# A change to a kernel

A Trainium2 kernel in Tile. Each change is traced through the code before it is run; then its result is given, and at the end why.

## The inputs

The reference program's inputs, by name, type and shape:

~~~text
x: float32 [64, 32, 256]
ctx_1024: float32 [64, 257, 256]
L0_xattn_Wq: float32 [256, 256]
L0_xattn_bq: float32 [256]
L0_xattn_Wk: float32 [256, 256]
L0_xattn_bk: float32 [256]
L0_xattn_Wv: float32 [256, 256]
L0_xattn_bv: float32 [256]
L0_xattn_Wo: float32 [256, 256]
L0_xattn_bo: float32 [256]
L0_attn_Wqkv: float32 [256, 768]
L0_attn_bqkv: float32 [768]
L0_attn_Wout: float32 [256, 256]
L0_attn_bout: float32 [256]
L0_attn_Wgate: float32 [256, 256]
L0_attn_bgate: float32 [256]
L0_attn_pos_bias: float32 [40, 16]
L0_ffn_w_gate: float32 [768, 256]
L0_ffn_w_up: float32 [768, 256]
L0_ffn_w_down: float32 [256, 768]
L1_xattn_Wq: float32 [256, 256]
L1_xattn_bq: float32 [256]
L1_xattn_Wk: float32 [256, 256]
L1_xattn_bk: float32 [256]
L1_xattn_Wv: float32 [256, 256]
L1_xattn_bv: float32 [256]
L1_xattn_Wo: float32 [256, 256]
L1_xattn_bo: float32 [256]
L1_attn_Wqkv: float32 [256, 768]
L1_attn_bqkv: float32 [768]
L1_attn_W1p: float32 [256, 64]
L1_attn_W2p: float32 [256, 64]
L1_attn_plucker_scale: float32 [16]
L1_attn_Wout: float32 [256, 256]
L1_attn_bout: float32 [256]
L1_ffn_w1_w: float32 [1024, 256]
L1_ffn_w1_s: float32 [1024]
L1_ffn_w2_w: float32 [1024, 256]
L1_ffn_w2_s: float32 [1024]
L1_ffn_h1_w: float32 [1024, 1024]
L1_ffn_h1_s: float32 [1024]
L1_ffn_h2_w: float32 [1024, 1024]
L1_ffn_h2_s: float32 [1024]
L1_ffn_w3_w: float32 [256, 1024]
L1_ffn_w3_s: float32 [256]
~~~

## The kernel

This version passes the check below. Parts that the changes do not touch are left out, as marked.

~~~python
from contextlib import ExitStack
import numpy as np
import concourse.bass as bass
import concourse.tile as tile
from concourse import bass_isa, mybir
from concourse._compat import with_exitstack
from concourse.masks import make_identity
F32 = mybir.dt.float32
AF = mybir.ActivationFunctionType
ALU = mybir.AluOpType
AX = mybir.AxisListType
PSUM = bass.MemoryType.PSUM
B, L, D, S = 64, 32, 256, 257
H, HD = 16, 16
NT = B * L
P = 128
NTILE = NT // P
NST = NTILE // 4
ST = 4 * P
CH = 86
F0 = 768
F1 = 1024
# ... lines 23 to 26 left out
_COLS = {}
_n = 0
for _name, _w in (
    ("x0_bq", 2), ("x0_bk", 2), ("a0_bq", 2), ("a0_bk", 2), ("a0_bg", 2),
    ("x1_bq", 2), ("x1_bk", 2), ("a1_bq", 2), ("a1_bk", 2), ("plk", 1),
    ("w1_s", 8), ("w2_s", 8), ("h1_s", 8), ("h2_s", 8),
):
    _COLS[_name] = (_n, _n + _w)
    _n += _w
NCOL = _n
_ROWS = {n: i for i, n in enumerate(
    ("x0_bv", "x0_bo", "a0_bv", "a0_bo", "x1_bv", "x1_bo", "a1_bv", "a1_bo", "w3_s"))}
NROW = len(_ROWS)
M_H8, M_H16, M_CAUSAL, M_BATCH, M_J = 0, 8, 24, 56, 60
NMASK = M_J + 96
def bc(ap, axis, n):
    a = ap.unsqueeze(axis)
    shape = list(a.shape)
    shape[axis] = n
    return a.to_broadcast(shape)
@with_exitstack
def tile_perceiver(ctx: ExitStack, tc: tile.TileContext, d: dict, out: bass.AP):
# ... lines 49 to 62 stand in the diff
        nc.sync.dma_start(x[:, 4 * st : 4 * st + 4, :], x_view[:, 4 * st : 4 * st + 4, :])
    cols = const.tile([P, NCOL], F32, tag="cols", name="cols")
    nc.scalar.dma_start(cols, d["cols"])
    masks = const.tile([P, NMASK], F32, tag="masks", name="masks")
    nc.scalar.dma_start(masks, d["masks"])
    rows = const.tile([P, NROW, D], F32, tag="rows", name="rows")
    nc.scalar.dma_start(
        rows.rearrange("p r e -> p (r e)"), d["rows"].partition_broadcast(P)
    )
    posb = const.tile([P, H, L], F32, tag="posb", name="posb")
    nc.scalar.dma_start(posb.rearrange("p h s -> p (h s)"), d["posb"])
    ident = const.tile([P, P], F32, tag="ident", name="ident")
    make_identity(nc, ident)
    eps = const.tile([P, 1], F32, tag="eps", name="eps")
    nc.gpsimd.memset(eps, EPS)
    def col(name, i=0):
        a = _COLS[name][0] + i
        return cols[:, a : a + 1]
    def row(name):
        return rows[:, _ROWS[name], :]
    h8 = masks[:, M_H8 : M_H8 + 8]
    h16 = masks[:96, M_H16 : M_H16 + 16]
# ... lines 85 to 92 stand in the diff
    def load_w(pool, name, n, kt=2):
        w = pool.tile([P, kt, n], F32, tag=name, name=name)
        nc.sync.dma_start(w, d[name].rearrange("(k p) n -> p k n", p=P))
        return w
    def ln_stats(t0, n, tag):
        st6 = small.tile([P, n, 6], F32, tag=f"st6{tag}", name="st6", bufs=1)
        mv = small.tile([P, n, 2], F32, tag=f"mv{tag}", name="mv", bufs=2)
        for i in range(n):
            nc.vector.bn_stats(st6[:, i, :], x[:, t0 + i, :])
            nc.vector.bn_aggr(mv[:, i, :], st6[:, i, :])
        std = small.tile([P, n], F32, tag=f"std{tag}", name="std", bufs=1)
        nc.scalar.activation(std, mv[:, :, 1], AF.Sqrt, bias=eps)
        rstd = small.tile([P, n], F32, tag=f"rstd{tag}", name="rstd", bufs=2)
        nc.vector.reciprocal(rstd, std)
        return mv, rstd
    def ln_transposed(pool, t0, stats, i0, dst):
# ... lines 109 to 122 stand in the diff
                )
            nc.scalar.copy(dst[:, k, :], pt)
    def proj_T(w, c0, src, i):
        pm = mm_bank(i)
        for k in range(2):
            nc.tensor.matmul(
                pm, lhsT=w[:, k, c0 : c0 + P], rhs=src[:, k, :], start=(k == 0), stop=(k == 1)
            )
        return pm
    def proj_qk(pool, w, c0, src, bias, tag):
        o = pool.tile([P, 2, ST], F32, tag=tag, name=tag, bufs=2)
        for m in range(2):
# ... lines 135 to 152 stand in the diff
        qb = pool.tile([P, 2, 4, 8, L], F32, tag=tag, name=tag, bufs=2)
        for m in range(2):
            nc.vector.tensor_tensor(
                qb[:, m],
                bc(aT[:, m, i * P : (i + 1) * P].rearrange("p (b l) -> p b l", b=4), 2, 8),
                bc(bc(h8, 1, 4), 3, L),
# ... lines 159 to 193 stand in the diff
        on = pool.tile([P, H, HD], F32, tag="on", name="on", bufs=2)
# ... lines 195 to 201 stand in the diff
                on.rearrange("p h e -> p (h e)")[:, k * P : (k + 1) * P],
                ident,
            )
        oT = pool.tile([P, 2, P], F32, tag="oT", name="oT", bufs=2)
        pt2 = pt[:, : 2 * P].rearrange("p (k n) -> p k n", k=2)
        if gate is None:
            nc.scalar.copy(oT, pt2)
# ... lines 209 to 243 stand in the diff
                if next(gen, going) is going:
# ... lines 245 to 256 stand in the diff
    def add_row(st, name):
# ... lines 258 to 271 stand in the diff
        nc.sync.dma_start(cT[:, :, :ST], c_view[:, :, :ST])
        x0_wq = load_w(wp, "x0_wq", D)
        x0_wv = load_w(wp, "x0_wv", D)
        x0_wo = load_w(wp, "x0_wo", D)
        for st in range(1, NST):
            nc.sync.dma_start(cT[:, :, st * ST : (st + 1) * ST], c_view[:, :, st * ST : (st + 1) * ST])
# ... lines 278 to 329 stand in the diff
        wdnT = wp.tile([P, NF, D], F32, tag="wdnT", name="wdnT")
        def round_(t):
            nc.vector.tensor_scalar(t, t, MAGIC, MAGIC, ALU.add, ALU.subtract)
        with tc.tile_pool(name="deq", bufs=1) as pool:
            for name, dst, no, ni in (
                ("f0_up", wupT, F0, D), ("f0_gt", wgtT, F0, D), ("f0_dn", wdnT, D, F0),
            ):
                a = no // P
                w = pool.tile([P, a, ni], F32, tag="w", name="w", bufs=2)
                nc.sync.dma_start(w, d[name].rearrange("(a p) i -> p a i", p=P))
                nb = a * ni // 32
                wb = w.rearrange("p a (n e) -> p (a n) e", e=32)
                s = pool.tile([P, nb], F32, tag="s", name="s", bufs=2)
                nc.vector.tensor_reduce(s, wb, AX.X, ALU.max, apply_absolute_value=True)
                nc.vector.tensor_scalar(s, s, 1.0 / 7.0, 1e-12, ALU.mult, ALU.max)
                rs = pool.tile([P, nb], F32, tag="rs", name="rs", bufs=2)
                nc.vector.reciprocal(rs, s)
                nc.vector.tensor_tensor(wb, wb, bc(rs, 2, 32), ALU.mult)
                round_(wb)
# ... lines 349 to 355 stand in the diff
                            pt[:, n * P : (n + 1) * P], w[:, j, k * P : (k + 1) * P], ident
                        )
                    nc.scalar.copy(dst[:, k, j0 * P : (j0 + 2) * P], pt[:, : 2 * P])
        with tc.tile_pool(name="f0", bufs=1) as pool:
            def scale_of(mx, tag):
                m1 = small.tile([P, 1], F32, tag="m1", name="m1")
                nc.vector.tensor_reduce(m1, mx, AX.X, ALU.max)
                m2 = small.tile([P, 1], F32, tag="m2", name="m2")
                nc.gpsimd.partition_all_reduce(m2, m1, P, bass_isa.ReduceOp.max)
                s = small.tile([P, 1], F32, tag=f"s{tag}", name="s", bufs=1)
                nc.vector.tensor_scalar(s, m2, 1.0 / QMAX, 1e-12, ALU.mult, ALU.max)
                r = small.tile([P, 1], F32, tag=f"r{tag}", name="r", bufs=1)
                nc.vector.reciprocal(r, s)
                return s, r
            def qdq(t, sr, eng):
                s, r = sr
                eng.tensor_scalar(t, t, r, MAGIC, ALU.mult, ALU.add)
                eng.tensor_scalar(t, t, MAGIC, s, ALU.subtract, ALU.mult)
            xT = pool.tile([P, 2, NST, ST], F32, tag="xT", name="xT")
            mx = small.tile([P, 2 * NST], F32, tag="mx_x", name="mx_x", bufs=1)
            stats = ln_stats(0, NTILE, "all")
            for st in range(NST):
                ln_transposed(pool, 4 * st, stats, 4 * st, xT[:, :, st, :])
                for k in range(2):
                    nc.vector.tensor_reduce(
                        mx[:, 2 * st + k : 2 * st + k + 1], xT[:, k, st, :], AX.X, ALU.max,
                        apply_absolute_value=True,
                    )
            sr = scale_of(mx, "x")
            for st in range(NST):
                qdq(xT[:, :, st, :], sr, nc.vector)
# ... lines 387 to 389 left out
            for w, t, tag in ((wgtT, g, "g"), (wupT, u, "u")):
                mx = small.tile([P, NF], F32, tag=f"mx_{tag}", name="mx", bufs=1)
                for m in range(NF):
                    for n in range(NST):
                        pm = mm_bank(n)
                        for k in range(2):
                            nc.tensor.matmul(
                                pm, lhsT=w[:, k, m * P : (m + 1) * P], rhs=xT[:, k, n, :],
                                start=(k == 0), stop=(k == 1),
                            )
                        nc.scalar.copy(t[:, m, n * ST : (n + 1) * ST], pm)
                    nc.vector.tensor_reduce(
                        mx[:, m : m + 1], t[:, m, :], AX.X, ALU.max, apply_absolute_value=True
                    )
                srs.append(scale_of(mx, tag))
            mx = small.tile([P, NF, 2], F32, tag="mx_h", name="mx_h", bufs=1)
            HT = NT // 2
            for m in range(NF):
                for n in range(2):
# ... lines 409 to 411 left out
                    nc.scalar.activation(sg, gm, AF.Sigmoid)
                    nc.vector.tensor_scalar(sg, sg, 65536.0, 65535.0, ALU.mult, ALU.min)
                    round_(sg)
                    nc.vector.scalar_tensor_tensor(
                        gm, sg, 1.0 / 65536.0, gm, ALU.mult, ALU.mult
                    )
                    nc.vector.tensor_reduce(
                        mx[:, m, n : n + 1], gm, AX.X, ALU.max, apply_absolute_value=True
                    )
                qdq(u[:, m, :], srs[1], nc.gpsimd)
            sr = scale_of(mx.rearrange("p m n -> p (m n)"), "h")
            mx = small.tile([P, NF], F32, tag="mx_o", name="mx_o", bufs=1)
            for m in range(NF):
                qdq(g[:, m, :], sr, nc.vector)
                nc.vector.tensor_tensor(u[:, m, :], g[:, m, :], u[:, m, :], ALU.mult)
                nc.vector.tensor_reduce(
                    mx[:, m : m + 1], u[:, m, :], AX.X, ALU.max, apply_absolute_value=True
                )
            sr = scale_of(mx, "o")
# ... lines 431 to 437 stand in the diff
                            start=(m == 0), stop=(m == NF - 1),
                        )
                    nc.vector.tensor_tensor(x[:, t, :], po[:, :D], x[:, t, :], ALU.add)
    w_f1a = ctx.enter_context(tc.tile_pool(name="w_f1a", bufs=1))
    ctx_v = d["ctxT"].rearrange("(k p) b s -> p k b s", p=P)
    with tc.tile_pool(name="x1", bufs=1) as pool:
        vbs = []
        for n in range(3):
            vb = pool.tile([CH, 3, H, 17], F32, tag=f"vb{n}", name=f"vb{n}")
            nc.gpsimd.memset(vb[:, :, :, HD : HD + 1], 1.0)
            vbs.append(vb)
        cts = {}
        def load_ctx(b2):
            if b2 < B // 2:
                cts[b2] = pool.tile([P, 2, 2, S], F32, tag="ct", name="ct", bufs=4)
                for k in range(2):
                    nc.sync.dma_start(cts[b2][:, k], ctx_v[:, k, 2 * b2 : 2 * b2 + 2, :])
        for b2 in range(3):
# ... lines 456 to 469 stand in the diff
                        start=(k == 0), stop=(k == 1),
                    )
                nc.scalar.activation(kb[:, m, :], pm[:, :S], AF.Identity, bias=col("x1_bk", m))
# ... lines 473 to 479 stand in the diff
                        start=(k == 0), stop=(k == 1),
                    )
                nc.vector.tensor_tensor(
                    vb[:r, c, :, 0:HD],
                    pm[:r, :D].rearrange("p (h e) -> p h e", h=H),
                    row("x1_bv")[:r].rearrange("p (h e) -> p h e", h=H),
                    ALU.add,
# ... lines 487 to 493 stand in the diff
                    lhsT=qb[:, gr // 2, j, hs : hs + 4, :].rearrange("p h l -> p (h l)"),
                    rhs=kb[:, gr // 2, :],
                    start=True, stop=True,
                )
                nm = small.tile([P, 1], F32, tag="nm", name="nm", bufs=4)
                nc.vector.tensor_reduce(nm, ps[:, :S], AX.X, ALU.max, negate=True)
                nc.scalar.activation(pe[:, gr, :], ps[:, :S], AF.Exp, bias=nm)
            return pe, vb
        def weigh(b, pe, vb, ot):
            j = b % 4
# ... lines 504 to 510 stand in the diff
                    )
                dst = pT[:r, c].rearrange("p g n -> p (g n)")
                if c == 1:
# ... lines 514 to 520 stand in the diff
                    nc.tensor.matmul(
                        po[:, gr * 68 : (gr + 1) * 68],
                        lhsT=pT[:r, c, gr, :],
                        rhs=vb[:r, c, 4 * gr : 4 * gr + 4, :].rearrange("p h e -> p (h e)"),
                        start=(c == 0), stop=(c == 2),
                    )
            pv = po[:, : 4 * 68].rearrange("p (g h e) -> p g h e", g=4, h=4)
            for hh in range(4):
                nc.vector.tensor_copy(
                    ot[j * L : (j + 1) * L, :, hh, :], pv[hh * L : (hh + 1) * L, :, hh, :]
                )
        def close(t, ot):
            on = normalize(pool, ot.rearrange("p g h e -> p (g h) e"))
            yield
            yield from out_proj(pool, t, on, x1_wo)
        stats = ln_stats(0, NTILE, "all")
        def queries(st):
            xT = pool.tile([P, 2, ST], F32, tag="xT", name="xT", bufs=2)
            ln_transposed(pool, 4 * st, stats, 4 * st, xT)
            add_row(st, "x1_bo")
            return proj_qk(pool, x1_wq, 0, xT, "x1_bq", "qT")
        pending, closing = None, iter(())
        qT = queries(0)
        for t in range(NTILE):
            qb = spread(pool, qT, t % 4, "qb")
            ot = pool.tile([P, 4, 4, 17], F32, tag="ot", name="ot", bufs=2)
            for j in range(4):
                b = 4 * t + j
                if b % 2 == 0:
                    load_ctx(b // 2 + 3)
                pe, vb = attend(b, qb)
                next(closing, None)
                if pending is not None:
                    weigh(*pending)
                    if j == 0:
                        closing = close(t - 1, pending[3])
                pending = (b, pe, vb, ot)
            if t % 4 == 3 and t + 1 < NTILE:
                qT = queries(t // 4 + 1)
# ... lines 560 to 572 stand in the diff
                        pm[:, i * P : (i + 1) * P], lhsT=xT[:, k, i * P : (i + 1) * P],
                        rhs=a1_wp[:, k, :], start=(k == 0), stop=(k == 1),
                    )
            pm4 = pm.rearrange("p (i c) -> p i c", i=4)
            nc.scalar.copy(p1, pm4[:, :, 0:64])
            nc.scalar.copy(p2, pm4[:, :, 64:128])
            a = p1.rearrange("p i (h c) -> p (i h) c", c=4)
            b = p2.rearrange("p i (h c) -> p (i h) c", c=4)
            ln = pool.tile([P, NP, 6], F32, tag="ln", name="ln")
            tmp = pool.tile([P, NP, 6], F32, tag="lt", name="lt")
            c0 = 0
            for f in range(3):
                n = 3 - f
                fa = a[:, :, f : f + 1].to_broadcast([P, NP, n])
                fb = b[:, :, f : f + 1].to_broadcast([P, NP, n])
                sl = slice(c0, c0 + n)
                nc.vector.tensor_tensor(ln[:, :, sl], b[:, :, f + 1 : 4], fa, ALU.mult)
                nc.vector.tensor_tensor(tmp[:, :, sl], a[:, :, f + 1 : 4], fb, ALU.mult)
                c0 += n
            nc.vector.tensor_tensor(ln, ln, tmp, ALU.subtract)
            nc.vector.tensor_tensor(tmp, ln, ln, ALU.mult)
            ss = pool.tile([P, NP], F32, tag="ss", name="ss", bufs=2)
            nc.vector.tensor_reduce(ss, tmp, AX.X, ALU.add)
            nc.vector.tensor_scalar(ss, ss, 1e-24, None, ALU.max)
            nc.scalar.activation(ss, ss, AF.Sqrt)
            rn = pool.tile([P, NP], F32, tag="rn", name="rn", bufs=2)
# ... lines 599 to 637 stand in the diff
        out_v = out.rearrange("(t p) e -> p t e", p=P)
        for st in range(NST):
            xT = pool.tile([P, 2, ST], F32, tag="xT", name="xT", bufs=2)
            ln_transposed(pool, 4 * st, stats, 4 * st, xT)
            h = pool.tile([P, MF, ST], F32, tag="h", name="h")
            for m in range(MF):
                pa = proj_T(f1_w1, m * P, xT, 0)
                sl = pool.tile([P, ST], F32, tag="sl", name="sl", bufs=2)
                nc.scalar.activation(sl, pa, AF.Silu, scale=col("w1_s", m))
                pb = proj_T(f1_w2, m * P, xT, 1)
                nc.vector.scalar_tensor_tensor(
                    h[:, m, :], pb, col("w2_s", m), sl, ALU.mult, ALU.mult
                )
            for w, s, tag in ((f1_h1, "h1_s", "h1"), (f1_h2, "h2_s", "h2")):
                hn = pool.tile([P, MF, ST], F32, tag=tag, name=tag)
                for m in range(MF):
                    pm = mm_bank(m)
                    for k in range(MF):
                        nc.tensor.matmul(
                            pm, lhsT=w[:, k, m * P : (m + 1) * P], rhs=h[:, k, :],
                            start=(k == 0), stop=(k == MF - 1),
                        )
                    nc.scalar.activation(hn[:, m, :], pm, AF.Gelu, scale=col(s, m))
# ... lines 661 to 667 stand in the diff
                        start=(k == 0), stop=(k == MF - 1),
                    )
                y = pool.tile([P, D], F32, tag="y", name="y", bufs=3)
                nc.vector.tensor_tensor(y, po[:, :D], row("w3_s"), ALU.mult)
                nc.vector.tensor_tensor(y, y, x[:, t, :], ALU.add)
                nc.sync.dma_start(out_v[:, t, :], y)
def _masks():
    m = np.zeros((P, NMASK), np.float32)
    p = np.arange(P)
    m[p, M_H8 + p // HD] = 0.25
    m[p[:96], M_H16 + p[:96] // 6] = 1.0
    m[:, M_CAUSAL : M_CAUSAL + L] = np.where(np.arange(L)[None] <= (p % L)[:, None], 0.0, NEG)
    m[p, M_BATCH + p // L] = 1.0
    for c, sign in enumerate((1.0, -1.0, 1.0, 1.0, -1.0, 1.0)):
        for h in range(H):
            m[6 * h + c, M_J + 6 * h + 5 - c] = sign
    return m
def _layout(a):
    T = np.ascontiguousarray
    x0, a0, f0 = (lambda n: a["L0_xattn_" + n]), (lambda n: a["L0_attn_" + n]), (lambda n: a["L0_ffn_" + n])
    x1, a1, f1 = (lambda n: a["L1_xattn_" + n]), (lambda n: a["L1_attn_" + n]), (lambda n: a["L1_ffn_" + n])
    ctx = a["ctx_1024"]
    plk = np.zeros((P, 1), np.float32)
    plk[:96, 0] = np.repeat(a1("plucker_scale"), 6)
    parts = {
        "x0_bq": x0("bq"), "x0_bk": x0("bk"),
        "a0_bq": a0("bqkv")[:D], "a0_bk": a0("bqkv")[D : 2 * D], "a0_bg": a0("bgate"),
        "x1_bq": x1("bq"), "x1_bk": x1("bk"),
        "a1_bq": a1("bqkv")[:D], "a1_bk": a1("bqkv")[D : 2 * D],
        "w1_s": f1("w1_s"), "w2_s": f1("w2_s"), "h1_s": f1("h1_s"), "h2_s": f1("h2_s"),
    }
    cols = [plk if n == "plk" else parts[n].reshape(-1, P).T for n in _COLS]
    rows = {
        "x0_bv": x0("bv"), "x0_bo": x0("bo"), "a0_bv": a0("bqkv")[2 * D :], "a0_bo": a0("bout"),
        "x1_bv": x1("bv"), "x1_bo": x1("bo"), "a1_bv": a1("bqkv")[2 * D :], "a1_bo": a1("bout"),
        "w3_s": f1("w3_s"),
    }
    off = np.maximum(np.arange(P)[:, None] % L - np.arange(L)[None], 0)
    posb = a0("pos_bias")[off].transpose(0, 2, 1).reshape(P, H * L)
    return {
        "x": a["x"].reshape(NT, D),
        "ctxT": T(ctx.transpose(2, 0, 1)),
        "ctx32T": T(ctx[:, :L].transpose(2, 0, 1)).reshape(D, NT),
        "cols": T(np.concatenate(cols, axis=1)),
        "rows": T(np.concatenate([rows[n] for n in _ROWS])),
        "masks": _masks(),
        "posb": T(posb),
        "x0_wq": T(x0("Wq").T), "x0_wk": T(x0("Wk").T), "x0_wv": T(x0("Wv").T), "x0_wo": T(x0("Wo").T),
        "a0_wqkv": a0("Wqkv"), "a0_wg": a0("Wgate"), "a0_wo": a0("Wout"),
        "f0_up": f0("w_up"), "f0_gt": f0("w_gate"), "f0_dn": f0("w_down"),
        "x1_wq": T(x1("Wq").T), "x1_wk": T(x1("Wk").T), "x1_wv": T(x1("Wv").T), "x1_wo": T(x1("Wo").T),
        "a1_wqkv": a1("Wqkv"), "a1_wp": T(np.concatenate([a1("W1p"), a1("W2p")], axis=1)),
        "a1_wo": a1("Wout"),
        "f1_w1": T(f1("w1_w").T), "f1_w2": T(f1("w2_w").T), "f1_h1": T(f1("h1_w").T),
        "f1_h2": T(f1("h2_w").T), "f1_w3": T(f1("w3_w").T),
    }
def kernel(**inputs):
    import concourse.bacc as _bacc
    from concourse.bass_utils import run_bass_kernel_spmd as _run
    nc = _bacc.Bacc("TRN2", target_bir_lowering=False, num_devices=1)
    arrays, aps = {}, {}
    for name, a in _layout({k: np.asarray(v) for k, v in inputs.items()}).items():
# ... lines 730 to 738 left out
    return np.asarray(r.results[0]["out_0_dram"]).reshape(B, L, D)
~~~

## The check

Each version is built for the chip and then run in the instruction-level simulator with its race detector on. The run must end, and the outputs must be finite and agree with the reference within bounds. A version can fail by a data race, a semaphore race, a deadlock, NaN or inf, wrong values, a read of memory that it has not written, or a refusal by the build. The simulator fills memory that was never written with NaN and refuses most reads of bytes that still belong to an earlier tile. Tile gives a tile its slot at its first write; tiles of one tag take their slots in the order in which the code first writes them, while other ready work may be reordered; a deadlock over slots is found when the kernel is built.

## Change 1, to the kernel above

~~~diff
--- before.py
+++ after.py
@@ -49,14 +49,15 @@
     nc = tc.nc
     const = ctx.enter_context(tc.tile_pool(name="const", bufs=1))
     small = ctx.enter_context(tc.tile_pool(name="small", bufs=3))
-    psT = ctx.enter_context(tc.tile_pool(name="psT", bufs=2, space=PSUM))
-    psP = ctx.enter_context(tc.tile_pool(name="psP", bufs=2, space=PSUM))
-    psS = ctx.enter_context(tc.tile_pool(name="psS", bufs=2, space=PSUM))
-    psO = ctx.enter_context(tc.tile_pool(name="psO", bufs=2, space=PSUM))
-    def bank(pool, tag):
-        return pool.tile([P, 512], F32, tag=tag, name=tag)
+    ps = {}
+    def psum_plan(stack, **bufs):
+        ps.clear()
+        for tag, n in bufs.items():
+            ps[tag] = stack.enter_context(tc.tile_pool(name=f"ps_{tag}", bufs=n, space=PSUM))
+    def bank(tag):
+        return ps[tag].tile([P, 512], F32, tag=tag, name=tag)
     def mm_bank(i):
-        return bank(psP, "mm") if i % 2 == 0 else bank(psS, "sc")
+        return bank("mm") if i % 2 == 0 or "sc" not in ps else bank("sc")
     x = const.tile([P, NTILE, D], F32, tag="x", name="x")
     x_view = d["x"].rearrange("(t p) e -> p t e", p=P)
     for st in range(NST):
@@ -85,8 +86,22 @@
     causal = masks[:, M_CAUSAL : M_CAUSAL + L]
     bmask = masks[:, M_BATCH : M_BATCH + 4]
     jmat = masks[:96, M_J : M_J + 96]
-    nc.vector.tensor_tensor(posb, posb, bc(causal, 1, H), ALU.add)
-    mask0 = bc(causal, 1, H)
+    posb2 = const.tile([P, 2, 2, 2, 4, L], F32, tag="posb2", name="posb2")
+    posr = posb.rearrange("p (m r h) s -> p m r h s", m=2, r=2)
+    for i2 in range(2):
+        for m in range(2):
+            for r in range(2):
+                nc.vector.tensor_tensor(posb2[:, r, i2, m], posr[:, m, r], bc(causal, 1, 4), ALU.add)
+    posb2 = posb2.rearrange("p r i m h s -> p (r i m h) s")
+    mask0 = bc(causal, 1, 32)
+    h4 = const.tile([P, 4], F32, tag="h4", name="h4")
+    nc.vector.tensor_tensor(h4, h8[:, 0:4], h8[:, 4:8], ALU.add)
+    bias_of_head = {}
+    for _b in ("x0_bk", "a0_bk", "a1_bk"):
+        bh = const.tile([P, 2, 4], F32, tag=f"bh_{_b}", name=f"bh_{_b}")
+        c0 = _COLS[_b][0]
+        nc.vector.tensor_tensor(bh, bc(cols[:, c0 : c0 + 2], 2, 4), bc(h4, 1, 2), ALU.mult)
+        bias_of_head[_b] = bh
     half_bg = const.tile([P, 2], F32, tag="half_bg", name="half_bg")
     a = _COLS["a0_bg"][0]
     nc.vector.tensor_scalar(half_bg, cols[:, a : a + 2], 0.5, None, ALU.mult)
@@ -109,14 +124,14 @@
         mv, rstd = stats
         xns = []
         for i in range(4):
-            xn = pool.tile([P, D], F32, tag="xn", name="xn", bufs=4)
+            xn = pool.tile([P, D], F32, tag="xn", name="xn", bufs=3)
             nc.vector.tensor_scalar(
                 xn, x[:, t0 + i, :], mv[:, i0 + i, 0:1], rstd[:, i0 + i : i0 + i + 1],
                 ALU.subtract, ALU.mult,
             )
             xns.append(xn)
         for k in range(2):
-            pt = bank(psT, "tr")
+            pt = bank("tr" if "tr" in ps else "mm")
             for i in range(4):
                 nc.tensor.transpose(
                     pt[:, i * P : (i + 1) * P], xns[i][:, k * P : (k + 1) * P], ident
@@ -135,18 +150,40 @@
             pm = proj_T(w, c0 + m * P, src, m)
             nc.scalar.activation(o[:, m, :], pm, AF.Identity, bias=col(bias, m))
         return o
-    def proj_v(w, c0, src, bias, va):
-        for i in range(4):
-            pm = mm_bank(i)
-            for k in range(2):
-                nc.tensor.matmul(
-                    pm[:, :D], lhsT=src[:, k, i * P : (i + 1) * P], rhs=w[:, k, c0 : c0 + D],
-                    start=(k == 0), stop=(k == 1),
-                )
+    def proj_k_spread(pool, w, c0, src, bias):
+        kb = pool.tile([P, 2, 16, 4, L], F32, tag="kb", name="kb", bufs=2)
+        bh = bias_of_head[bias]
+        for m in range(2):
+            pm = proj_T(w, c0 + m * P, src, 0)
+            for h in range(4):
+                nc.scalar.activation(
+                    kb[:, m, :, h, :],
+                    pm.rearrange("p (b l) -> p b l", l=L),
+                    AF.Identity,
+                    bias=bh[:, m, h : h + 1],
+                    scale=h4[:, h : h + 1],
+                )
+        return kb
+    def row2(pool, name):
+        r2 = pool.tile([P, 2, D], F32, tag="row2", name="row2", bufs=1)
+        nc.gpsimd.tensor_copy(r2, bc(row(name), 1, 2))
+        return r2
+    def proj_v(w, c0, src, r2, vz):
+        for p2 in range(2):
+            pm = bank("mm")
+            for i2 in range(2):
+                i = 2 * p2 + i2
+                for k in range(2):
+                    nc.tensor.matmul(
+                        pm[:, i2 * D : (i2 + 1) * D],
+                        lhsT=src[:, k, i * P : (i + 1) * P],
+                        rhs=w[:, k, c0 : c0 + D],
+                        start=(k == 0), stop=(k == 1),
+                    )
             nc.vector.tensor_tensor(
-                va[:, i, :, 0:HD],
-                pm[:, :D].rearrange("p (h e) -> p h e", h=H),
-                row(bias).rearrange("p (h e) -> p h e", h=H),
+                vz[:, 2 * p2 : 2 * p2 + 2].rearrange("p i q c e -> p (i q) c e")[:, :, 0:3:2, :],
+                pm.rearrange("p (q c e) -> p q c e", c=2, e=HD),
+                r2.rearrange("p i (q c e) -> p (i q) c e", c=2, e=HD),
                 ALU.add,
             )
     def spread(pool, aT, i, tag):
@@ -159,35 +196,100 @@
                 ALU.mult,
             )
         return qb
-    def causal_scores(pool, qT, kT, i, mask, extra=None):
-        kb = spread(pool, kT, i, "kb")
-        ps = bank(psS, "sc")
+    def pair_scores(qT, kb, ip, extra=None):
+        sc = ps["sc2"].tile([P, 2, 512], F32, tag="sc2", name="sc2")
+        for i2 in range(2):
+            i = 2 * ip + i2
+            c0 = i2 * 256
+            if extra is not None:
+                lT, jbs = extra
+                jb = jbs[i2].rearrange("p b (m r h) s -> p b r m (h s)", m=2, r=2)
+                for b in range(4):
+                    at = i * P + b * L
+                    for r in range(2):
+                        nc.tensor.matmul(
+                            sc[b * L : (b + 1) * L, r, c0 : c0 + 256],
+                            lhsT=lT[:, at : at + L],
+                            rhs=jb[:, b, r],
+                            start=True, stop=False,
+                        )
+            for m in range(2):
+                for b in range(4):
+                    at = i * P + b * L
+                    for r in range(2):
+                        rs = slice(64 * r, 64 * r + 64)
+                        nc.tensor.matmul(
+                            sc[b * L : (b + 1) * L, r, c0 + m * P : c0 + (m + 1) * P],
+                            lhsT=qT[rs, m, at : at + L],
+                            rhs=kb[rs, m, 4 * i + b].rearrange("p h s -> p (h s)"),
+                            start=extra is None, stop=extra is None or m == 1,
+                        )
+        return sc
+    def pair_weights(pool, sc, mask):
+        sm = pool.tile([P, 32, L], F32, tag="sm", name="sm", bufs=2)
+        nc.vector.tensor_tensor(
+            sm, sc.rearrange("p r (x s) -> p (r x) s", s=L), mask, ALU.add
+        )
+        mx = small.tile([P, 32], F32, tag="mx", name="mx")
+        nc.vector.tensor_reduce(mx, sm, AX.X, ALU.max)
+        nc.vector.tensor_tensor(sm, sm, bc(mx, 2, L), ALU.subtract)
+        pe = sm
+        nc.scalar.activation(pe, sm, AF.Exp)
+        yield
+        sums = small.tile([P, 32], F32, tag="sums", name="sums")
+        nc.vector.tensor_reduce(sums, pe, AX.X, ALU.add)
+        rec = small.tile([P, 32], F32, tag="rec2", name="rec2")
+        nc.vector.reciprocal(rec, sums)
+        nc.vector.tensor_tensor(pe, pe, bc(rec, 2, L), ALU.mult)
+        pt = pool.tile([P, 32, L], F32, tag="pt", name="pt", bufs=1)
+        nc.vector.transpose(
+            pt.rearrange("p x l -> p (x l)"), pe.rearrange("p x l -> p (x l)")
+        )
+        pb = pool.tile([P, 32, 4, L], F32, tag="pb", name="pb", bufs=2)
         for b in range(4):
-            at = i * P + b * L
-            rs = slice(b * L, (b + 1) * L)
-            if extra is not None:
-                lT, jb = extra
-                nc.tensor.matmul(
-                    ps[rs, :],
-                    lhsT=lT[:, at : at + L],
-                    rhs=jb[:, b].rearrange("p h s -> p (h s)"),
-                    start=True, stop=False,
-                )
+            nc.scalar.activation(pb[:, :, b, :], pt, AF.Copy, scale=bmask[:, b : b + 1])
+        yield pb
+    def pair_out(pool, t, ip, pb, vz, w, gate=None):
+        po = bank("o")
+        for i2 in range(2):
+            for m in range(2):
+                for h2 in range(2):
+                    for j in range(4):
+                        h8 = 2 * j + h2
+                        nc.tensor.matmul(
+                            po[32 * j : 32 * j + 32, i2 * 256 + m * P : i2 * 256 + (m + 1) * P],
+                            lhsT=vz[:, 2 * ip + i2, 4 * m + j, h2 : h2 + 2, :].rearrange(
+                                "p c e -> p (c e)"
+                            ),
+                            rhs=pb[:, (h8 // 4) * 16 + i2 * 8 + m * 4 + h8 % 4].rearrange(
+                                "p b l -> p (b l)"
+                            ),
+                            start=(h2 == 0), stop=(h2 == 1),
+                        )
+        oT = pool.tile([P, 2, 2, P], F32, tag="oT2", name="oT2", bufs=2)
+        if gate is None:
+            nc.scalar.copy(oT, po.rearrange("p (i m n) -> p i m n", i=2, m=2))
+        else:
+            nc.vector.tensor_tensor(
+                oT, po.rearrange("p (i m n) -> p i m n", i=2, m=2),
+                gate.rearrange("p m (i n) -> p i m n", i=2), ALU.mult,
+            )
+        yield
+        py = bank("o")
+        for i2 in range(2):
             for m in range(2):
                 nc.tensor.matmul(
-                    ps[rs, m * 256 : (m + 1) * 256],
-                    lhsT=qT[:, m, at : at + L],
-                    rhs=kb[:, m, b].rearrange("p h s -> p (h s)"),
-                    start=extra is None, stop=extra is None or m == 1,
-                )
-        sm = pool.tile([P, H, L], F32, tag="sm", name="sm", bufs=2)
-        nc.vector.tensor_tensor(sm, ps.rearrange("p (h s) -> p h s", h=H), mask, ALU.add)
-        mx = small.tile([P, H], F32, tag="mx", name="mx")
-        nc.vector.tensor_reduce(mx, sm, AX.X, ALU.max)
-        nc.vector.tensor_tensor(sm, sm, bc(mx, 2, L), ALU.subtract)
-        pe = pool.tile([P, H * L], F32, tag="pe", name="pe", bufs=2)
-        nc.scalar.activation(pe, sm.rearrange("p h s -> p (h s)"), AF.Exp)
-        return pe
+                    py[:, i2 * D : (i2 + 1) * D], lhsT=oT[:, i2, m, :], rhs=w[:, m, :],
+                    start=(m == 0), stop=(m == 1),
+                )
+        xs = x[:, t : t + 2, :]
+        nc.vector.tensor_tensor(xs, py.rearrange("p (i e) -> p i e", i=2), xs, ALU.add)
+    def pair(pool, st, ip, qT, kb, vz, mask, w, gate=None, extra=None):
+        sc = pair_scores(qT, kb, ip, extra)
+        pb = None
+        for pb in pair_weights(pool, sc, mask):
+            yield
+        yield from pair_out(pool, 4 * st + 2 * ip, ip, pb, vz, w, gate)
     def normalize(pool, o17):
         rec = small.tile([P, H], F32, tag="rec", name="rec")
         nc.vector.reciprocal(rec, o17[:, :, HD])
@@ -195,7 +297,7 @@
         nc.vector.tensor_tensor(on, o17[:, :, 0:HD], bc(rec, 2, HD), ALU.mult)
         return on
     def out_proj(pool, t, on, w, gate=None):
-        pt = bank(psT, "tr")
+        pt = bank("tr")
         for k in range(2):
             nc.tensor.transpose(
                 pt[:, k * P : (k + 1) * P],
@@ -209,35 +311,13 @@
         else:
             nc.vector.tensor_tensor(oT, pt2, gate, ALU.mult)
         yield
-        po = bank(psO, "o")
+        po = bank("o")
         for k in range(2):
             nc.tensor.matmul(
                 po[:, :D], lhsT=oT[:, k, :], rhs=w[:, k, :], start=(k == 0), stop=(k == 1)
             )
         nc.vector.tensor_tensor(x[:, t, :], po[:, :D], x[:, t, :], ALU.add)
-    def causal_out(pool, t, pe, va, i, w, gate=None):
-        pt = pool.tile([P, H * L], F32, tag="pt", name="pt", bufs=2)
-        nc.vector.transpose(pt, pe)
-        pb = pool.tile([P, H, 4, L], F32, tag="pb", name="pb", bufs=2)
-        nc.vector.tensor_tensor(
-            pb,
-            bc(pt.rearrange("p (h l) -> p h l", h=H), 2, 4),
-            bc(bc(bmask, 1, H), 3, L),
-            ALU.mult,
-        )
-        yield
-        po = bank(psO, "o")
-        for h in range(H):
-            nc.tensor.matmul(
-                po[:, h * 17 : (h + 1) * 17],
-                lhsT=pb[:, h].rearrange("p b l -> p (b l)"),
-                rhs=va[:, i, h, :],
-                start=True, stop=True,
-            )
-        on = normalize(pool, po[:, : H * 17].rearrange("p (h e) -> p h e", h=H))
-        yield
-        yield from out_proj(pool, t, on, w, gate)
-    def tile_pipeline(prelude, tile_):
+    def pair_pipeline(prelude, pair_):
         going = []
         def step():
             for gen in list(going):
@@ -245,12 +325,11 @@
                     going.remove(gen)
         now = prelude(0)
         for st in range(NST):
-            for i in range(4):
-                gen = tile_(st, i, now)
+            for ip in range(2):
+                going.append(pair_(st, ip, now))
                 step()
-                if i == 1 and st + 1 < NST:
+                if ip == 0 and st + 1 < NST:
                     ahead = prelude(st + 1)
-                going.append(gen)
             now = ahead
         while going:
             step()
@@ -258,14 +337,18 @@
         xs = x[:, 4 * st : 4 * st + 4, :]
         nc.gpsimd.tensor_tensor(xs, xs, bc(row(name), 1, 4), ALU.add)
     def value_tiles(pool):
-        vas = []
+        vzs = []
         for n in range(2):
-            va = pool.tile([P, 4, H, 17], F32, tag=f"va{n}", name=f"va{n}", bufs=1)
-            nc.gpsimd.memset(va[:, :, :, HD : HD + 1], 1.0)
-            vas.append(va)
-        return vas
-    w_l1 = ctx.enter_context(tc.tile_pool(name="w_l1", bufs=1))
-    with tc.tile_pool(name="w_l0", bufs=1) as wp, tc.tile_pool(name="l0", bufs=1) as pool:
+            vz = pool.tile([P, 4, 8, 3, HD], F32, tag=f"vz{n}", name=f"vz{n}", bufs=1)
+            nc.gpsimd.memset(vz, 0.0)
+            vzs.append(vz)
+        return vzs
+    with (
+        ExitStack() as psx,
+        tc.tile_pool(name="w_l0", bufs=1) as wp,
+        tc.tile_pool(name="l0", bufs=1) as pool,
+    ):
+        psum_plan(psx, mm=2, o=2, sc2=2)
         x0_wk = load_w(wp, "x0_wk", D)
         cT = wp.tile([P, 2, NT], F32, tag="cT", name="cT")
         c_view = d["ctx32T"].rearrange("(k p) n -> p k n", p=P)
@@ -278,52 +361,56 @@
         a0_wqkv = load_w(wp, "a0_wqkv", 3 * D)
         a0_wg = load_w(wp, "a0_wg", D)
         a0_wo = load_w(wp, "a0_wo", D)
-        x1_wq = load_w(w_l1, "x1_wq", D)
-        x1_wk = load_w(w_l1, "x1_wk", D)
-        x1_wv = load_w(w_l1, "x1_wv", D)
-        x1_wo = load_w(w_l1, "x1_wo", D)
-        a1_wqkv = load_w(w_l1, "a1_wqkv", 3 * D)
-        a1_wp = load_w(w_l1, "a1_wp", P)
-        a1_wo = load_w(w_l1, "a1_wo", D)
-        vas = value_tiles(pool)
+        vzs = value_tiles(pool)
         stats = ln_stats(0, NTILE, "all")
-        def prelude_x0(st):
+        r2 = row2(pool, "x0_bv")
+        def prelude_x0(st, r2=r2):
             xT = pool.tile([P, 2, ST], F32, tag="xT", name="xT", bufs=2)
             ln_transposed(pool, 4 * st, stats, 4 * st, xT)
             add_row(st, "x0_bo")
             cs = cT[:, :, st * ST : (st + 1) * ST]
-            kT = proj_qk(pool, x0_wk, 0, cs, "x0_bk", "kT")
+            kb = proj_k_spread(pool, x0_wk, 0, cs, "x0_bk")
             qT = proj_qk(pool, x0_wq, 0, xT, "x0_bq", "qT")
-            proj_v(x0_wv, 0, cs, "x0_bv", vas[st % 2])
-            return kT, qT
-        def tile_x0(st, i, pre):
-            kT, qT = pre
-            pe = causal_scores(pool, qT, kT, i, mask0)
-            return causal_out(pool, 4 * st + i, pe, vas[st % 2], i, x0_wo)
-        tile_pipeline(prelude_x0, tile_x0)
-        def prelude_a0(st):
+            proj_v(x0_wv, 0, cs, r2, vzs[st % 2])
+            return kb, qT
+        def pair_x0(st, ip, pre):
+            kb, qT = pre
+            return pair(pool, st, ip, qT, kb, vzs[st % 2], mask0, x0_wo)
+        pair_pipeline(prelude_x0, pair_x0)
+        r2 = row2(pool, "a0_bv")
+        def prelude_a0(st, r2=r2):
             xT = pool.tile([P, 2, ST], F32, tag="xT", name="xT", bufs=2)
             ln_transposed(pool, 4 * st, ln_stats(4 * st, 4, "st"), 0, xT)
             add_row(st, "a0_bo")
-            kT = proj_qk(pool, a0_wqkv, D, xT, "a0_bk", "kT")
+            kb = proj_k_spread(pool, a0_wqkv, D, xT, "a0_bk")
             qT = proj_qk(pool, a0_wqkv, 0, xT, "a0_bq", "qT")
-            gate = pool.tile([P, 2, ST], F32, tag="gate", name="gate", bufs=3)
+            gate = pool.tile([P, 2, ST], F32, tag="gate", name="gate", bufs=2)
             for m in range(2):
                 pm = proj_T(a0_wg, m * P, xT, m)
                 nc.scalar.activation(
                     gate[:, m, :], pm, AF.Tanh, bias=half_bg[:, m : m + 1], scale=0.5
                 )
             nc.vector.tensor_scalar(gate, gate, 0.5, 0.5, ALU.mult, ALU.add)
-            proj_v(a0_wqkv, 2 * D, xT, "a0_bv", vas[st % 2])
-            return kT, qT, gate
-        def tile_a0(st, i, pre):
-            kT, qT, gate = pre
-            pe = causal_scores(pool, qT, kT, i, posb)
-            return causal_out(
-                pool, 4 * st + i, pe, vas[st % 2], i, a0_wo, gate[:, :, i * P : (i + 1) * P]
+            proj_v(a0_wqkv, 2 * D, xT, r2, vzs[st % 2])
+            return kb, qT, gate
+        def pair_a0(st, ip, pre):
+            kb, qT, gate = pre
+            return pair(
+                pool, st, ip, qT, kb, vzs[st % 2], posb2, a0_wo,
+                gate[:, :, ip * 2 * P : (ip + 1) * 2 * P],
             )
-        tile_pipeline(prelude_a0, tile_a0)
+        pair_pipeline(prelude_a0, pair_a0)
+    w_l1 = ctx.enter_context(tc.tile_pool(name="w_l1", bufs=1))
+    x1_wq = load_w(w_l1, "x1_wq", D)
+    x1_wk = load_w(w_l1, "x1_wk", D)
+    x1_wv = load_w(w_l1, "x1_wv", D)
+    x1_wo = load_w(w_l1, "x1_wo", D)
+    a1_wqkv = load_w(w_l1, "a1_wqkv", 3 * D)
+    a1_wp = load_w(w_l1, "a1_wp", P)
+    a1_wo = load_w(w_l1, "a1_wo", D)
     NF = F0 // P
+    ps4 = ExitStack()
+    psum_plan(ps4, tr=2, mm=2, sc=2, o=2)
     with tc.tile_pool(name="w_f0", bufs=1) as wp:
         wupT = wp.tile([P, 2, F0], F32, tag="wupT", name="wupT")
         wgtT = wp.tile([P, 2, F0], F32, tag="wgtT", name="wgtT")
@@ -349,7 +436,7 @@
                 nc.vector.tensor_tensor(wb, wb, bc(s, 2, 32), ALU.mult)
                 blocks = [(k, j) for k in range(ni // P) for j in range(a)]
                 for n0 in range(0, len(blocks), 2):
-                    pt = bank(psT, "tr")
+                    pt = bank("tr")
                     k, j0 = blocks[n0]
                     for n, (_, j) in enumerate(blocks[n0 : n0 + 2]):
                         nc.tensor.transpose(
@@ -431,7 +518,7 @@
             for n in range(NST):
                 qdq(u[:, :, n * ST : (n + 1) * ST], sr, nc.vector)
                 for t in range(4 * n, 4 * n + 4):
-                    po = bank(psO, "o")
+                    po = bank("o")
                     for m in range(NF):
                         nc.tensor.matmul(
                             po[:, :D], lhsT=u[:, m, t * P : (t + 1) * P], rhs=wdnT[:, m, :],
@@ -456,14 +543,13 @@
             load_ctx(b2)
         f1_w1 = load_w(w_f1a, "f1_w1", F1)
         f1_w2 = load_w(w_f1a, "f1_w2", F1)
-        f1_h1 = load_w(w_f1a, "f1_h1", F1, kt=8)
         rows_of = [CH, CH, S - 2 * CH]
         def attend(b, qb):
             j = b % 4
             ct = cts[b // 2][:, :, b % 2, :]
             kb = pool.tile([P, 2, S], F32, tag="kb", name="kb", bufs=2)
             for m in range(2):
-                pm = bank(psP, "mm")
+                pm = bank("mm")
                 for k in range(2):
                     nc.tensor.matmul(
                         pm[:, :S], lhsT=x1_wk[:, k, m * P : (m + 1) * P], rhs=ct[:, k, :],
@@ -473,7 +559,7 @@
             vb = vbs[b % 3]
             for c in range(3):
                 r = rows_of[c]
-                pm = bank(psP, "mm")
+                pm = bank("mm")
                 for k in range(2):
                     nc.tensor.matmul(
                         pm[:r, :D], lhsT=ct[:, k, c * CH : c * CH + r], rhs=x1_wv[:, k, :],
@@ -487,7 +573,7 @@
                 )
             pe = pool.tile([P, 4, S], F32, tag="pe", name="pe", bufs=2)
             for gr in range(4):
-                ps = bank(psS, "sc")
+                ps = bank("sc")
                 hs = 4 * (gr % 2)
                 nc.tensor.matmul(
                     ps[:, :S],
@@ -504,7 +590,7 @@
             pT = pool.tile([CH, 3, 4, P], F32, tag="pT", name="pT", bufs=2)
             for c in range(3):
                 r = rows_of[c]
-                pt = bank(psT, "tr")
+                pt = bank("tr")
                 for gr in range(4):
                     nc.tensor.transpose(
                         pt[:r, gr * P : (gr + 1) * P], pe[:, gr, c * CH : c * CH + r], ident
@@ -514,7 +600,7 @@
                     nc.vector.tensor_copy(dst, pt[:r, :])
                 else:
                     nc.scalar.copy(dst, pt[:r, :])
-            po = bank(psO, "o")
+            po = bank("o")
             for gr in range(4):
                 for c in range(3):
                     r = rows_of[c]
@@ -560,13 +646,15 @@
         weigh(*pending)
         for _ in close(NTILE - 1, ot):
             pass
-    with tc.tile_pool(name="a1", bufs=1) as pool:
-        vas = value_tiles(pool)
+    ps4.close()
+    with ExitStack() as psx, tc.tile_pool(name="a1", bufs=1) as pool:
+        psum_plan(psx, mm=2, o=2, sc2=2)
+        vzs = value_tiles(pool)
         NP = 4 * H
         def lines_of(st, xT):
             p1 = pool.tile([P, 4, 64], F32, tag="p1", name="p1")
             p2 = pool.tile([P, 4, 64], F32, tag="p2", name="p2")
-            pm = bank(psP, "mm")
+            pm = bank("mm")
             for i in range(4):
                 for k in range(2):
                     nc.tensor.matmul(
@@ -599,39 +687,44 @@
             nc.vector.reciprocal(rn, ss)
             nc.vector.tensor_tensor(ln, ln, bc(rn, 2, 6), ALU.mult)
             lf = ln.rearrange("p (i h) c -> p i (h c)", i=4)
-            pt = bank(psT, "tr")
+            pt = bank("mm")
             for i in range(4):
                 nc.tensor.transpose(pt[:96, i * P : (i + 1) * P], lf[:, i, :], ident)
             lT = pool.tile([96, ST], F32, tag="lT", name="lT", bufs=2)
             nc.scalar.copy(lT, pt[:96, :])
-            pj = bank(psP, "mm")
+            pj = bank("mm")
             nc.tensor.matmul(pj[:96, :], lhsT=jmat, rhs=lT, start=True, stop=True)
             jT = pool.tile([96, ST], F32, tag="jT", name="jT", bufs=2)
             nc.scalar.activation(jT, pj[:96, :], AF.Copy, scale=col("plk")[:96])
             return lT, jT
-        def prelude_a1(st):
+        r2 = row2(pool, "a1_bv")
+        def prelude_a1(st, r2=r2):
             xT = pool.tile([P, 2, ST], F32, tag="xT", name="xT")
             ln_transposed(pool, 4 * st, ln_stats(4 * st, 4, "st"), 0, xT)
             add_row(st, "a1_bo")
             lT, jT = lines_of(st, xT)
-            kT = proj_qk(pool, a1_wqkv, D, xT, "a1_bk", "kT")
+            kb = proj_k_spread(pool, a1_wqkv, D, xT, "a1_bk")
             qT = proj_qk(pool, a1_wqkv, 0, xT, "a1_bq", "qT")
-            proj_v(a1_wqkv, 2 * D, xT, "a1_bv", vas[st % 2])
-            return kT, qT, lT, jT
-        def tile_a1(st, i, pre):
-            kT, qT, lT, jT = pre
-            jb = pool.tile([96, 4, H, L], F32, tag="jb", name="jb", bufs=2)
-            nc.gpsimd.tensor_tensor(
-                jb,
-                bc(jT[:, i * P : (i + 1) * P].rearrange("p (b l) -> p b l", b=4), 2, H),
-                bc(bc(h16, 1, 4), 3, L),
-                ALU.mult,
-            )
-            pe = causal_scores(pool, qT, kT, i, mask0, (lT, jb))
-            return causal_out(pool, 4 * st + i, pe, vas[st % 2], i, a1_wo)
-        tile_pipeline(prelude_a1, tile_a1)
+            proj_v(a1_wqkv, 2 * D, xT, r2, vzs[st % 2])
+            return kb, qT, lT, jT
+        def pair_a1(st, ip, pre):
+            kb, qT, lT, jT = pre
+            jbs = []
+            for i in (2 * ip, 2 * ip + 1):
+                jb = pool.tile([96, 4, H, L], F32, tag="jb", name="jb", bufs=2)
+                nc.gpsimd.tensor_tensor(
+                    jb,
+                    bc(jT[:, i * P : (i + 1) * P].rearrange("p (b l) -> p b l", b=4), 2, H),
+                    bc(bc(h16, 1, 4), 3, L),
+                    ALU.mult,
+                )
+                jbs.append(jb)
+            yield from pair(pool, st, ip, qT, kb, vzs[st % 2], mask0, a1_wo, extra=(lT, jbs))
+        pair_pipeline(prelude_a1, pair_a1)
     MF = F1 // P
+    psum_plan(ctx, tr=2, mm=2, sc=2, o=2)
     with tc.tile_pool(name="w_f1b", bufs=1) as wp, tc.tile_pool(name="f1", bufs=1) as pool:
+        f1_h1 = load_w(wp, "f1_h1", F1, kt=8)
         f1_h2 = load_w(wp, "f1_h2", F1, kt=8)
         f1_w3 = load_w(wp, "f1_w3", D, kt=8)
         stats = ln_stats(0, NTILE, "all")
@@ -661,7 +754,7 @@
                 h = hn
             for i in range(4):
                 t = 4 * st + i
-                po = bank(psO, "o")
+                po = bank("o")
                 for k in range(MF):
                     nc.tensor.matmul(
                         po[:, :D], lhsT=h[:, k, i * P : (i + 1) * P], rhs=f1_w3[:, k, :],
~~~

### Trace

1. Hunks in order.
 - PSUM pools become a `ps` dict filled by `psum_plan`; `mm_bank` returns "mm" when "sc" is absent.
 - `posb2`, `h4` and `bias_of_head` are new constants.
 - `xn` goes from 4 to 3 buffers, and `pt` falls back to "mm".
 - `proj_k_spread`, `row2` and a paired `proj_v` writing `vz` are new.
 - `pair_scores`, `pair_weights` and `pair_out` replace the causal helpers. `sc2` covers two banks, and `pt` has 1 buffer.
 - `pair_pipeline` replaces `tile_pipeline`.
 - `value_tiles` makes two zeroed `vz` tiles.
 - In l0, `gate` goes from 3 to 2 buffers. The `w_l1` loads move later.
 - f0 and x1 use the new `bank`; `f1_h1` moves to `w_f1b`.
 - a1 uses pairs, with two `jb` tiles per pair.

2. PSUM plan. `mm=2, o=2, sc2=2`: `sc2` is [P,2,512] F32, 4 KiB or two banks, so 2+2+4 = 8. The other plan is 2+2+2+2 = 8. `ps4.close()` precedes the a1 plan, and `psx` closes before `psum_plan(ctx, ...)`. Both plans fill the eight banks exactly.

3. Constants. `h8[p, p//16] = 0.25`, so `h4[p, (p//16)%4] = 0.25`. `kb = h4*k + bias*h4` equals the former (k+bias)*0.25 within a 64-partition half. `posb2[:, r, i2, m] = posr[:, m, r] + causal` is ordered (r i m h), the same as `sc` columns r, i2*256 + m*128 + h*32. For r=1, i2=1, m=1, h=3 the index is 16+8+4+3 = 31. The mapping holds.

4. Do the score matmuls put different row tiles into one bank? `rs = slice(64*r, 64*r+64)` writes `sc[..., r, ...]`, so row tile 0 writes bank 0 and row tile 1 writes bank 1. The Trainium skill's PSUM page forbids only the same bank for different row tiles. The K=96 extra matmul uses rows overlapping both. Its `start=True` for i2=1 clears bits of columns 0:256, whose sums are already finished. This closes.

5. Value layout. `vz` [P,4,8,3,16] receives even heads at c=0 and odd heads at c=2; `memset(vz, 0.0)` gives c=1. `h2:h2+2` selects [v,0] or [0,v]. For m=1, j=3, h2=1, `h8`=7 and the `pb` index is 16+i2*8+4+3, the right head. Output is at partition 96+16+e. In `po`, each quadrant j starts at h2=0 and accumulates at h2=1 before that quadrant's next start. The zero region is bank × quadrant on the PSUM page, so the other quadrants' starts do no harm. The local name `h8` shadows the outer one only inside `pair_out`.

6. Generator stages of `pair`. A: scores through Exp, then yield. B: sums, transpose, `pb`, then `yield pb`. C: `pair_out` reads `vz` and `pb`, then reads `gate`, then yield. D: `py` and the residual. `going.append(...)` comes before `step()`, so pair τ runs A at step τ, B at τ+1, C at τ+2 and D at τ+3, with older generators first in a step. `sm`, `pb` and `oT2` (2 buffers each) and `pt` (1) are each read before the write that needs their slot, so these tags close.

7. Does `prelude(st+1)` come after the last use of what it replaces? NST = 4.
 - Step 0: A(0,0). Prelude(1) writes `vzs[1]`.
 - Step 1: B(0,0), A(0,1).
 - Step 2: C(0,0), B(0,1), A(1,0). Prelude(2) then writes `vzs[0]`.
 - Step 3: D(0,0), C(0,1), B(1,0), A(1,1). C(0,1) reads `vzs[0]`, slices 2 and 3.

 Prelude(2) has already replaced the values of st=0, so pair (0,1) gets the values of st=2. The last such trip is prelude(3) after step 4, with C(1,1) at step 5 reading `vzs[1]`. In x0 this is ordered but wrong data. The removed pipeline ran the `po` matmuls of tile (st-1,3) at the step of i=1, just before the prelude.

8. The same order applies to `gate` in a0, now `bufs=2`. Gate(0) and gate(1) hold both slots. Prelude(2) first-writes gate(2) in `nc.scalar.activation(gate[:, m, :], pm, AF.Tanh, ...)`. Gate(0) still has its read in C(0,1), `nc.vector.tensor_tensor(oT, po..., gate...)`, issued later in the code. Can reordering let that read go first?
 - That read needs `po` of C(0,1).
 - `po` reads `vz[:, 2 or 3]` of `vzs[0]`, and the write before it in code order is `proj_v` p2=1 of prelude(2).
 - That `proj_v` needs a "mm" bank. "mm" has 2 buffers and "sc" is absent, so the two gate projections `proj_T(a0_wg, m*P, xT, m)` take both.
 - Those banks are released only when the Tanh activations read them, and these write gate(2).
 - gate(2) needs gate(0) released, which needs the read in C(0,1).

 The circle closes. Reordering cannot break it, because same-tag tiles are first written in code order and the `vz` read has a true dependency. With three gate slots gate(2) would not have waited, so the cut from 3 to 2 closes the circle.

9. Is the circle avoided by `kb`, `qT` or `xT`? Their last reads are in stage A or in the prelude; kb(0) is last read by A(0,1) at step 1, before prelude(2). These free in time and neither add nor remove an edge.

10. Space in a1, since it looks near the limit of about 208 KiB. Constants are about 33312, `w_l1` 17408 and `w_f1a` 16384, in all 67104. The pool: `xn` 3072, `xT` 4096, `kb` 32768, `qT` 8192, `row2` 2048, `vz` 12288, `sm` 8192, `pt` 4096, `pb` 32768, `oT2` 4096, `jb` 16384, `lT` and `jT` 8192, `p1` and `p2` 2048, `ln` and `lt` 3072, `ss` and `rn` 1024, in all 142336. `small` with 32-byte padding is about 3264. The sum is 212704, which fits narrowly. The l0 phase totals roughly 190 KiB.

11. Remaining operands. `row2` copies SBUF to SBUF on gpsimd, legal. `jb[:, b, r]` is [96,2,128] against 256 output columns, equal in count. The two-bank vector read is supported by the Trainium skill's page on advanced engine details. `r2=r2` binds each stage's own tile, and the moved weights are loaded before x1 and a1 read them.

12. Weighing. Two faults follow from one late stage C: stale `vz` ownership gives finite wrong values in every attention block, and the `gate` slot circle in a0 lets no schedule finish. The circle holds on every schedule and is found while the kernel is built, before any value can be compared. The forecast is a deadlock over slots, with wrong values as the fault behind it.

Verdict before the run: it deadlocks (chance of passing: 3 in 100).

### Result

The version deadlocked.

~~~text
DeadlockException: Deadlock detected!
Tile xn_1775 (needed by I-1776, InstTensorScalarPtr from kernel.py::128) is waiting for a slot of tag 'xn' (without tag= or offset=, a tile's tag is its name) of pool 'l0' (bufs=3); all of that tag's slots are held by xn_1769, xn_1771, xn_1773.
Tile gate_1548 (needed by I-1552, InstActivation from kernel.py::390) is waiting for a slot of tag 'gate' (without tag= or offset=, a tile's tag is its name) of pool 'l0' (bufs=2); all of that tag's slots are held by gate_1208, gate_1329.
Tile mm_1558 (needed by I-1559, InstMatmult from kernel.py::177) is waiting for a slot of tag 'mm' (without tag= or offset=, a tile's tag is its name) of pool 'ps_mm' (bufs=2); all of that tag's slots are held by mm_1549, mm_1553.
Tile pb_1710 (needed by I-1711, InstActivation from kernel.py::250) is waiting for a slot of tag 'pb' (without tag= or offset=, a tile's tag is its name) of pool 'l0' (bufs=2); all of that tag's slots are held by pb_1444, pb_1618.
Tile pt_1882 (needed by I-1883, InstStreamTranspose from kernel.py::245) is waiting for a slot of tag 'pt' (without tag= or offset=, a tile's tag is its name) of pool 'l0' (bufs=1); all of that tag's slots are held by pt_1708.
If the tiles on a line above must be live at the same time, raise bufs= for their tag or give some of them another tag.
  line 829, in kernel: with tile.TileContext(nc) as tc:
~~~

## Trying a fix

Steps 7 and 8 found this: gate_1548 waits for gate_1208 or gate_1329, while mm_1549 and mm_1553 are held and mm_1558 waits. The xn, pb and pt lines are work stuck behind it. The prelude must follow stage C of the preceding strip's second pair.

~~~diff
--- before.py
+++ after.py
@@ -329,5 +329,5 @@
                 going.append(pair_(st, ip, now))
                 step()
-                if ip == 0 and st + 1 < NST:
+                if ip == 1 and st + 1 < NST:
                     ahead = prelude(st + 1)
             now = ahead
~~~

`prelude(2)` now follows step 3, where C(0,1) reads `vzs[0]` and gate(0); `prelude(3)` follows step 5, where C(1,1) reads `vzs[1]` and gate(1). That covers all three attention blocks and adds no bytes. Four `xn` tiles over three slots remain, but the second bank lets the k=1 transposes of the first tile free one. The a1 total, 212704 of about 212,800 bytes, is the main risk. Chance of passing: 82 in 100.

The patched version passed the check.

The pass confirms that this order builds and gives right values in the simulator; the patched version was not run on a chip. The patch cures the fault, and the stale `vz` values of step 7 with it. It gives up issuing the next prelude before a strip's second pair. Third `gate` and `vz` tiles would be another place, but in a1 a `vz` tile adds 6144 bytes to 212704, over the limit of about 208 KiB.

## Why change 1 failed

The rule that decides the case stands in the check's text: a tile gets its slot at its first write, tiles of one tag take slots in code order, and a circle of waits that slots close is a deadlock. Here two waits for slots, on `gate` and on "mm", are joined by the read of `vz`, which must follow `proj_v`. The kernel before the change was protected: `gate` had `bufs=3`, and the `po` matmuls of the last tile of the preceding strip ran just before the prelude.

The second fault has its own rule. A read placed in the code after an overwrite of the same tile is ordered after it and gets the new data, so no race is reported. The patch puts the read of `vz` first again.

On a chip. The build stops while the instructions are being ordered, so no program exists and nothing reaches a chip.

The trace in hindsight. The forecast was right, and by the real cause. Steps 6 to 8 decided it: the four stages, C(0,1) after prelude(2), and the circle over slots. Step 12 is false in one phrase, "stale `vz` ownership gives finite wrong values in every attention block": x0, a0 and a1 use `pair_pipeline`, but x1 reads its own `vbs`. That second fault is real in the code but was never run, since the build stopped first; the patched version does not have it. Its pass also settles the doubts over space in step 10 and over the head and bank mapping in steps 3 to 5, as far as the check goes.

To carry over. When the stages of a software pipeline are regrouped, or a tag loses a slot as `gate` did from three to two, write out the step of each last read against the step at which the prelude writes that buffer again. Count the yields that the caller passes on, not only those in the function at hand.
